# A change to a kernel

A Trainium2 kernel in raw Bass. Each change is traced through the code before it is run; then its result is given, and at the end why.

## The inputs

From the reference program:

~~~python
kernel_name = 'mk_vit_tower_d2_tok_img768_r4_ec25e6'
~~~

The reference program's inputs, by name, type and shape:

~~~text
x: float32 [16, 3, 96, 96]
L0_tok_ln1_g: float32 [768]
L0_tok_ln1_b: float32 [768]
L0_tok_W: float32 [768, 192]
L0_tok_b: float32 [192]
L0_tok_ln2_g: float32 [192]
L0_tok_ln2_b: float32 [192]
L0_tok_cls_token: float32 [192]
L0_tok_pos_embed: float32 [1, 37, 192]
L0_attn_log_slope: float32 [12]
L0_attn_Wq: float32 [192, 192]
L0_attn_Wk: float32 [192, 192]
L0_attn_Wv: float32 [192, 192]
L0_attn_Wo: float32 [192, 192]
L0_attn_Wg1: float32 [192, 16]
L0_attn_Wg2: float32 [16, 192]
L0_attn_ln_w: float32 [192]
L0_attn_ln_b: float32 [192]
L0_ffn_norm1_w: float32 [192]
L0_ffn_w_qkv: float32 [192, 1152]
L0_ffn_w_out: float32 [768, 192]
L0_ffn_norm2_w: float32 [192]
L0_ffn_w_router: float32 [192, 16]
L0_ffn_w_gate_up: float32 [16, 192, 768]
L0_ffn_w_down: float32 [16, 384, 192]
L1_attn_w_qkv: float32 [576, 192]
L1_attn_g_qkv: float32 [192]
L1_attn_w_proj: float32 [192, 192]
L1_attn_g_proj: float32 [192]
L1_ffn_gate_weight: float32 [8, 192]
L1_ffn_gate_bias: float32 [8]
L1_ffn_w1: float32 [8, 128, 192]
L1_ffn_w2: float32 [8, 192, 128]
L1_ffn_w3: float32 [8, 128, 192]
L1_ffn_sw1: float32 [128, 192]
L1_ffn_sw2: float32 [192, 128]
L1_ffn_sw3: float32 [128, 192]
~~~

## The kernel

This version passes the check below. Parts that the changes do not touch are left out, as marked.

~~~python
from contextlib import ExitStack
import numpy as np
import concourse.bass as bass
from concourse import mybir
ALU = mybir.AluOpType
ACT = mybir.ActivationFunctionType
AX = mybir.AxisListType
F32 = mybir.dt.float32
BF16 = mybir.dt.bfloat16
U32 = mybir.dt.uint32
IMAGES = 16
PATCHES = 36
SEQ = PATCHES + 1
PER_TILE = 3
ROWS = PER_TILE * SEQ
TILES = -(-IMAGES // PER_TILE)
GROUP = 3
# ... lines 18 to 23 stand in the diff
PCH = PD // 128
HEADS = 12
HD1 = E // HEADS
HD2 = 64
KV = 3
REP = HEADS // KV
EXPERTS0, FF0 = 16, 384
EXPERTS1, FF1 = 8, 128
# ... lines 32 to 34 left out
BLOCK = 128
ASSIGNED = 2 * TOKENS
BLOCKS = (ASSIGNED + EXPERTS0 * (BLOCK - 1)) // BLOCK
OVERFLOW = BLOCKS - EXPERTS0
MORE = -(-TOKENS // BLOCK) - 1
SLOTS = BLOCKS * BLOCK
STAGES = {"first": range(EXPERTS0 + 3), "late": range(EXPERTS0 + 3, BLOCKS)}
# ... lines 42 to 46 left out
CONST_AT = {}
# ... lines 48 to 61 left out
def live_cols(g):
    return min(COLS, TOKENS - g * COLS)
# ... lines 64 to 70 left out
def vit_tower(nc, consts, patches, w_patch, ln1_gb, rows_e, pos_rows, cls_rows, slopes, wqk1, wv1, wo1, wg1, wg2,
              norm_cols, wqk2, wv2, wout2, wrouter0, w_gate_up, w_down, w_tern, g_tern, w_gate1, gate_bias,
              w13, w2, out):
    with ExitStack() as ctx:
        S = Semaphores(nc, ctx)
# ... lines 76 to 86 stand in the diff
        wg1_sb = sb("wg1_sb", [KH, 2, KH])
        wg2_sb = sb("wg2_sb", [KH, 3, 128])
        ncol_sb = sb("norm_cols_sb", [KH, 2, 2])
        wqk2_sb = sb("wqk2_sb", [KH, 2, 8, 128])
        wv2_sb = sb("wv2_sb", [KH, 2, E])
# ... lines 92 to 100 stand in the diff
            return c_sb[0:rows, at:at + width]
        ident = const("ident")
        decay = sb("decay", [ROWS, 4, 3, ROWS])
# ... lines 104 to 113 left out
        area_a = sb("area_a", [128, TILES * PD])
        area_b = sb("area_b", [128, PCH * TILES * ROWS])
        area_c = sb("area_c", [128, 8 * TILES * ROWS])
        area_d = sb("area_d", [128, 12 * COLS])
        def part(area, at, rows, pattern, **sizes):
            n = 1
# ... lines 120 to 126 stand in the diff
        stats = sb("stats", [ROWS, TILES, 2, 6])
        mv = sb("mean_var", [ROWS, NORMS, TILES, 2])
        ve = sb("var_eps", [ROWS, NORMS, TILES])
# ... lines 130 to 137 left out
        qk1 = part(area_c, 0, 128, "a m n", a=2, m=3, n=TILES * ROWS)
        v1 = part(area_d, 0, ROWS, "t n", t=TILES, n=E)
        v1_wide = area_d[0:ROWS, 0:TILES * E + HD1]
        g1_t = part(area_d, TILES * E + HD1, KH, "n", n=TILES * ROWS)
        gate1, o1_c = (part(area_a, n * 3 * TILES * ROWS, 128, "m n", m=3, n=TILES * ROWS) for n in range(2))
        o_rows = sb("o_rows", [ROWS, TILES, E])
        PB = 3
        area_e = sb("area_e", [128, 2 * PB * HEADS * ROWS])
# ... lines 146 to 152 stand in the diff
        raw, rsin, rcos = (part(area_d, 4 * n * COLS, 128, "s b n", s=2, b=2, n=COLS) for n in range(3))
        qk2 = part(area_c, 0, 128, "m n", m=8, n=TILES * ROWS)
        v2 = sb("v2", [ROWS, TILES, KV, HD2])
        nmax = sb("nmax", [ROWS, TILES, HEADS])
        rsum = sb("rsum", [ROWS, TILES, HEADS])
# ... lines 158 to 164 left out
        slot_id, slot_tmp, slot_blank, source_u, dest_u = (
            part(area_d, TILES * BLOCK + 4 * TILES * BLOCKS + n * BLOCKS, 128, "n", n=BLOCKS) for n in range(5))
# ... lines 167 to 182 left out
        XB, YB = 4, 3
        xb = part(area_c, 0, 128, "s n", s=XB, n=E)
        xb_t = part(area_c, XB * E, KH, "s c n", s=2, c=2, n=BLOCK)
# ... lines 186 to 193 stand in the diff
            BF16).rearrange("p (k a n) -> p k a n", k=2 * TILES, a=2)
        silu_buf = part(area_c, 0, 128, "s n", s=2, n=TOKENS)
        hid = part(area_c, 2 * TOKENS, 128, "s c n", s=2, c=3, n=TOKENS)
# ... lines 197 to 199 left out
        q_int_t = area_d[0:KH, 4 * COLS:6 * COLS].bitcast(BF16).rearrange("p (c n) -> p c n", c=2)
        qa = y0
        qb = z0
        diag = part(area_d, 6 * COLS + TILES * HEADS * (HD1 + 1) + 32, ROWS, "s n", s=2, n=ROWS)
        dq = area_d[:, 0:TILES * ROWS]
        qk3 = qk1
        v3 = part(area_d, 6 * COLS, ROWS, "t h n", t=TILES, h=HEADS, n=HD1 + 1)
        v3_wide = part(area_d, 6 * COLS, ROWS, "n", n=TILES * HEADS * (HD1 + 1) + 32)
        o3_c = part(area_b, (EXPERTS1 + 1) * E, 128, "s n", s=2, n=COLS)
        o3 = o_rows
        comb1 = rt[5][:, :, 0:EXPERTS1]
# ... lines 211 to 215 left out
        def group_tiles(g):
            return range(g * GROUP, (g + 1) * GROUP)
        def gt(g):
            return slice(g * GROUP, (g + 1) * GROUP)
        def gcols(g, n=COLS):
            return slice(g * COLS, g * COLS + n)
        def on_tiles(ap, n=GROUP):
            return ap.unsqueeze(1).to_broadcast([ap.shape[0], n, ap.shape[1]])
        def along(ap, n):
            return ap.unsqueeze(2).to_broadcast([ap.shape[0], ap.shape[1], n])
        slot_of = {}
        ring = {"uses": 0, "freed": [[] for _ in range(RING)]}
        def take(pe, key, *freed_by):
# ... lines 229 to 231 left out
            ring["freed"][n] = list(freed_by)
            ring["uses"] += 1
            slot_of[key] = psum[n]
# ... lines 235 to 240 stand in the diff
        block = ctx.enter_context(nc.Block())
        @block.tensor
        def _(pe):
            mm, tr = nc.tensor.matmul, nc.tensor.transpose
            def rows_to_columns(src, g, key, ready, *freed_by):
                slot = take(pe, key, *freed_by)
                for c in range(2):
                    for i, t in enumerate(group_tiles(g)):
                        last = tr(slot[0:KH, c, i * ROWS:(i + 1) * ROWS], src[:, t, c * KH:(c + 1) * KH],
                                  ident[0:ROWS, 0:ROWS])
                last.then_inc(S[ready], 1)
            def project_rows(lhs, w, g, key, ready, *freed_by):
                slot = take(pe, key, *freed_by)
                for i, t in enumerate(group_tiles(g)):
                    for c in range(2):
# ... lines 256 to 262 stand in the diff
                    freed = ([("patch_t_dve", u + 1), ("patch_t_act", u + 1)] if g == 0
                             else [("patch_t_act", PCH // 2 + 2 * (u + 1))])
                    slot = take(pe, ("patch_t", g, u), *freed)
                    for b in range(2):
                        c = 2 * u + b
                        for i, t in enumerate(group_tiles(g)):
                            last = tr(slot[:, b, i * ROWS:(i + 1) * ROWS], patch_x[:, t, c * 128:(c + 1) * 128],
                                      ident[0:ROWS, 0:ROWS])
                    last.then_inc(S["patch_turned"], 1)
                pe.wait_ge(S["w_patch_loaded"], 16)
                pe.wait_ge(S["patch_t_dve"], PCH // 2)
                pe.wait_ge(S["patch_t_act"], PCH // 2 + g * PCH)
                slot = take(pe, ("embed", g), ("embed_biased", g + 1))
                for i, t in enumerate(group_tiles(g)):
                    for c in range(PCH):
                        last = mm(by_tile(slot)[:, i, :], patch_t[:, c, tile_cols(t)], wp_sb[:, c, :],
# ... lines 279 to 284 stand in the diff
                pe.wait_ge(S["x_t_ready"], g + 1)
                for m in range(3):
                    slot = take(pe, ("qk1", g, m), ("qk1_silu", 3 * g + m + 1))
                    for b in range(2):
                        for c in range(2):
                            last = mm(slot[:, b, 0:COLS], wqk1_sb[:, c, b, m, :], x_t[:, c, gcols(g)],
# ... lines 291 to 294 left out
                for c in range(2):
                    last = mm(slot[0:KH, 0, 0:COLS], wg1_sb[:, c, :], x_t[:, c, gcols(g)], start=(c == 0), stop=(c == 1))
                last.then_inc(S["g1_done"], 1)
                pe.wait_ge(S["g1_copied"], g + 1)
                for u, parts in enumerate(((0, 1), (2,))):
                    slot = take(pe, ("gate1", g, u), ("gate1_tanh", 2 * g + u + 1))
                    for b, m in enumerate(parts):
                        last = mm(slot[:, b, 0:COLS], wg2_sb[:, m, :], g1_t[:, gcols(g)], start=True, stop=True)
# ... lines 303 to 312 left out
            def decay_values(t):
                slot = take(pe, ("decay_out", t), ("o1_gated", t + 1))
                pe.wait_ge(S["energy_decayed"], 2 * t + 2)
                for m in range(3):
                    for j in range(4):
                        at = t * E + (4 * m + j) * HD1
# ... lines 319 to 331 left out
            for t in range(TILES):
                pe.wait_ge(S["qk1_silu"], 3 * (t // GROUP) + 3)
# ... lines 334 to 355 left out
            for g in range(GROUPS):
                pe.wait_ge(S["x_normed"], 2 + g + 1)
# ... lines 358 to 411 left out
            for t in range(TILES):
                pe.wait_ge(S["qk2_rotated"], 4 * (t // GROUP) + 4)
                pe.wait_ge(S["v2_copied"], t // GROUP + 1)
# ... lines 415 to 424 left out
            for g in range(GROUPS):
                pe.wait_ge(S["x_normed"], 4 + g + 1)
# ... lines 427 to 437 left out
            def feed_down(n, down, pieces, hidden_after):
                for g in range(GROUPS):
                    slot = take(pe, ("down", n, g), ("ff_added", GROUPS * n + g + 1))
                    pe.wait_ge(S["ff_hidden"], hidden_after)
                    for i, t in enumerate(group_tiles(g)):
                        rows = min(ROWS, TOKENS - t * ROWS)
# ... lines 444 to 450 left out
            for t in range(TILES):
                rows = min(ROWS, TOKENS - t * ROWS)
# ... lines 453 to 457 left out
            for k in range(2):
                for t in range(TILES):
                    rows = min(ROWS, TOKENS - t * ROWS)
# ... lines 461 to 467 left out
            def run_blocks(when):
# ... lines 469 to 475 left out
                def block_up(n):
# ... lines 477 to 479 left out
                    for gate_or_up in range(2):
                        for m in range(FF0 // 128):
                            at = gate_or_up * FF0 + m * 128
# ... lines 483 to 519 left out
            def project_ints(g):
# ... lines 521 to 529 left out
                for m in range(3):
                    slot = take(pe, ("qk3", g, m), ("k3_scaled", 3 * g + m + 1), ("q3_copied", 3 * g + m + 1))
                    for b in range(2):
                        for c in range(2):
                            at = b * 384 + m * 128
# ... lines 535 to 551 left out
            def attend3(t):
# ... lines 553 to 556 left out
                for m in range(3):
                    for j in range(4):
                        p = 3 * j + m
                        at = (t * HEADS + 4 * m + j) * (HD1 + 1)
# ... lines 561 to 570 left out
            for t in range(TILES):
                if t == 1:
                    project_ints(1)
                pe.wait_ge(S["k3_scaled"], 3 * (t // GROUP) + 3)
                pe.wait_ge(S["q3_copied"], 3 * (t // GROUP) + 3)
                pe.wait_ge(S["v3_scaled"], t // GROUP + 1)
# ... lines 577 to 596 left out
            pe.wait_ge(S["w_ff1_loaded"], 80)
# ... lines 598 to 601 left out
            for g in range(GROUPS):
                pe.wait_ge(S["x_normed"], 6 + g + 1)
                rows_to_columns(xn, g, ("x4_t", g), "x_turned", ("x_t_ready", 4 + g + 1))
                if not shared:
                    shared = [take(pe, ("ff", 0, part), ("ff_silu" if part == 0 else "ff_hidden", 1)) for part in range(2)]
                pe.wait_ge(S["x_t_ready"], 4 + g + 1)
                for part in range(2):
                    for c in range(2):
                        last = mm(shared[part][:, g, 0:live_cols(g)], w13(0)(c, part), x_t[:, c, gcols(g, live_cols(g))],
# ... lines 611 to 615 left out
            for n in range(1, EXPERTS1 + 2):
                if n <= EXPERTS1:
                    feed_up(n, w13(n), x_t)
                feed_down(n - 1, w2_sb[:, order[n - 1]].unsqueeze(1), 1, n)
        @block.sync
# ... lines 621 to 635 stand in the diff
            load(wg1_sb[:], wg1, "w_attn1_loaded")
            load(wg2_sb[:], wg2, "w_attn1_loaded")
            load(ncol_sb[:], norm_cols, "norm_cols_loaded")
            load(wqk2_sb[:], wqk2.rearrange("(c p) m n -> p c m n", p=KH), "w_attn2_loaded")
            load(wv2_sb[:], wv2.rearrange("(c p) n -> p c n", p=KH), "w_attn2_loaded")
# ... lines 641 to 649 stand in the diff
                if n < len(STAGES[when]):
                    if n >= UP_SLOTS:
                        sp.wait_ge(S[f"{when}_up"], 2 * (n - UP_SLOTS + 1))
                    load(wgu_sb[:, n % UP_SLOTS], w_gate_up[expert_of(STAGES[when][n])].rearrange("(c p) n -> p c n", p=KH),
                         f"{when}_up_loaded{n % UP_SLOTS}")
            def load_down(when, n):
                if n < len(STAGES[when]):
                    if n >= DOWN_SLOTS:
                        sp.wait_ge(S[f"{when}_down"], n - DOWN_SLOTS + 1)
                    load(wdn_sb[:, n % DOWN_SLOTS], w_down[expert_of(STAGES[when][n])].rearrange("(c p) n -> p c n", p=128),
# ... lines 660 to 664 left out
            def stream_blocks(when):
                for n in range(len(STAGES[when])):
                    load_up(when, n + UP_SLOTS)
# ... lines 668 to 677 stand in the diff
            stream_blocks("first")
            for n in range(YB):
                sp.wait_ge(S[f"first_stored{n}"], 16 * len(STAGES["first"][n::YB]))
            with sp.If(late):
                first_weights("late")
# ... lines 683 to 706 stand in the diff
                pool.wait_ge(S["norm_var"], nth(norm, g))
                nc.gpsimd.tensor_tensor(rstd[:, norm, gt(g)], ve[:, norm, gt(g)], half_neg[:, gt(g)],
                                        ALU.pow).then_inc(S["norm_rstd"], 1)
# ... lines 710 to 717 left out
            pool.wait_ge(S["rows_loaded"], 48)
            pool.wait_ge(S["consts_loaded"], 16)
            patch_row = const("is_patch", ROWS)
            nc.gpsimd.tensor_tensor(gm_rows[:], re_sb[:, 1, :], patch_row.to_broadcast([ROWS, E]), ALU.mult)
            nc.gpsimd.tensor_tensor(add_rows[:], re_sb[:, 2, :], patch_row.to_broadcast([ROWS, E]),
                                    ALU.mult).then_inc(S["embed_rows"], 1)
            pool.wait_ge(S["embed_rows"], 1)
            nc.gpsimd.tensor_tensor(add_rows[:], add_rows[:], pos_sb[:], ALU.add).then_inc(S["embed_rows"], 1)
            pool.wait_ge(S["embed_rows"], 2)
            nc.gpsimd.tensor_tensor(add_rows[:], add_rows[:], cls_sb[:], ALU.add).then_inc(S["embed_rows"], 1)
            nc.gpsimd.tensor_copy(causal_bf[:], const("causal", ROWS))
            nc.gpsimd.tensor_copy(block_bf[:], const("block", ROWS))
            nc.gpsimd.tensor_copy(before_bf[:], const("before"))
            nc.gpsimd.tensor_copy(ident_bf[:], ident).then_inc(S["masks_made"], 1)
# ... lines 732 to 760 left out
            def route_blocks(when):
                blocks = STAGES[when]
                def gather(n):
                    if n < len(blocks):
                        if n >= XB:
                            pool.wait_ge(S[f"{when}_turned"], n - XB + 1)
                        nc.gpsimd.indirect_dma_start(
                            xb[:, n % XB, :], None, xs_dram,
# ... lines 769 to 772 left out
                for n in range(len(blocks)):
                    gather(n + XB)
                    pool.wait_ge(S[f"{when}_out"], n + 1)
# ... lines 776 to 782 stand in the diff
            with pool.If(late):
                route_blocks("late")
# ... lines 785 to 790 left out
        def _(act):
            fn = nc.scalar.activation
            act.wait_ge(S["ln1_loaded"], 16)
            for g in range(GROUPS):
                for u in range(PCH // 2):
                    act.wait_ge(S["patch_turned"], 3 * g + u + 1)
                    for b in ((1,) if g == 0 else (0, 1)):
                        c = 2 * u + b
                        fn(patch_t[:, c, gcols(g)], slot_of[("patch_t", g, u)][:, b, 0:COLS], ACT.Identity,
                           scale=ln1_sb[:, 0, c:c + 1], bias=ln1_sb[:, 1, c:c + 1]).then_inc(S["patch_t_act"], 1)
            act.wait_ge(S["consts_loaded"], 16)
            act.wait_ge(S["slopes_loaded"], 16)
# ... lines 803 to 805 left out
            def columns(key, turned, n, g, dst, ready):
                act.wait_ge(S[turned], n)
                fn(dst[:, :, gcols(g)], slot_of[key][0:KH, :, 0:COLS], ACT.Copy).then_inc(S[ready], 1)
            for g in range(GROUPS):
                columns(("x0_t", g), "x_turned", g + 1, g, x_t, "x_t_ready")
                for m in range(3):
                    act.wait_ge(S["qk1_done"], 3 * g + m + 1)
                    fn(qk1[:, :, m, gcols(g)], slot_of[("qk1", g, m)][:, :, 0:COLS], ACT.Silu).then_inc(S["qk1_silu"], 1)
# ... lines 814 to 816 left out
                fn(g1_t[:, gcols(g)], slot_of[("g1", g)][0:KH, 0, 0:COLS], ACT.Copy).then_inc(S["g1_copied"], 1)
# ... lines 818 to 822 left out
            for g in range(GROUPS):
# ... lines 824 to 828 left out
                for u in range(4):
# ... lines 830 to 834 left out
                    fn(raw[:, n % 2], slot_of[("qk2", g, u)][:, :, 0:COLS], ACT.Copy).then_inc(S["qk2_raw"], 1)
# ... lines 836 to 840 left out
            def exps(n, unit, heads, src):
# ... lines 842 to 844 left out
                for i in range(heads):
                    at = 8 * unit + i
# ... lines 847 to 920 left out
            def scales_and_queries(g):
                int_columns(g, g)
                act.wait_ge(S["dq_done"], 3 * g + 3)
                fn(dq[:, gcols(g)], slot_of[("dq", g)][:, 0, 0:COLS], ACT.Copy).then_inc(S["dq_ready"], 1)
                for m in range(3):
                    act.wait_ge(S["qk3_done"], 3 * g + m + 1)
                    fn(qk3[:, 0, m, gcols(g)], slot_of[("qk3", g, m)][:, 0, 0:COLS], ACT.Copy).then_inc(S["q3_copied"], 1)
            def columns3(t):
# ... lines 929 to 931 left out
                fn(o3_c[:, t % 2, :], slot_of[("attend3", t)][:, 0, 0:COLS], ACT.Copy).then_inc(S["o3_columns"], 1)
# ... lines 933 to 952 left out
            for g in range(GROUPS):
                act.wait_ge(S["logits1_done"], g + 1)
                fn(lg[:, gt(g), 0:EXPERTS1], by_tile(slot_of[("logits1", g)], EXPERTS1),
# ... lines 956 to 961 stand in the diff
            link = {"n": 0}
            def after(ins):
# ... lines 964 to 966 left out
            def statistics(norm, g, src, square=False, pieces=1, rms=None, plain=True, begun=0):
                width = src.shape[2] // pieces
                for i, t in enumerate(group_tiles(g)):
# ... lines 970 to 974 left out
                for t in group_tiles(g):
# ... lines 976 to 997 left out
            dve.wait_ge(S["patch_loaded0"], 16 * GROUP)
            statistics(LN_PATCH, 0, patch_x[:, gt(0), :], pieces=2)
            dve.wait_ge(S["patch_loaded1"], 16 * GROUP)
            for p in range(2):
                v.bn_stats(stats[:, GROUP, p, :], patch_x[:, GROUP, p * PD // 2:(p + 1) * PD // 2])
            normalise(LN_PATCH, 0, patch_x[:, gt(0), :], patch_x[:, gt(0), :]).then_inc(S["patch_normed"], 1)
            statistics(LN_PATCH, 1, patch_x[:, gt(1), :], pieces=2, begun=1)
            normalise(LN_PATCH, 1, patch_x[:, gt(1), :], patch_x[:, gt(1), :]).then_inc(S["patch_normed"], 1)
# ... lines 1006 to 1012 left out
            dve.wait_ge(S["rows_loaded"], 48)
            for g in range(GROUPS):
# ... lines 1015 to 1026 left out
                normalise(LN_H0, g, xn[:, gt(g), :], h[0][:, gt(g), :]).then_inc(S["x_normed"], 1)
# ... lines 1028 to 1030 left out
            v.tensor_tensor(flat, flat, on_tiles(keep, HEADS), ALU.mult).then_inc(S["decay_ready"], 1)
            dve.wait_ge(S["decay_ready"], 1)
            def gated(t):
                dve.wait_ge(S["decay_out_done"], t + 1)
                dve.wait_ge(S["gate1_tanh"], 2 * (t // GROUP) + 2)
# ... lines 1036 to 1059 left out
            def gqa_rows(g):
                normalise(LN_H1, g, xn[:, gt(g), :], h[1][:, gt(g), :], rms=RMS_GQA).then_inc(S["x_normed"], 1)
# ... lines 1062 to 1099 left out
            def negative_max(n, unit, src, per):
                dve.wait_ge(S["score_done"], 2 * n + unit + 1)
                at = (8 if n < TILES else 6) * unit
# ... lines 1103 to 1126 left out
            for g in range(GROUPS):
# ... lines 1128 to 1132 left out
                normalise(RMS_MOE, g, xr[:, gt(g), 0:E], hh[:, gt(g), :], centre=False).then_inc(S["x_normed"], 1)
# ... lines 1134 to 1178 left out
            after(v.tensor_scalar(slot_tile[:, 0, :], slot_12, (BLOCK - 1) / 2, 1.0 / BLOCK, ALU.subtract, ALU.mult))
            after(v.tensor_scalar(slot_tile[:, 0, :], slot_tile[:, 0, :], MAGIC, None, ALU.add))
            after(v.tensor_scalar(slot_tile[:, 1, :], slot_tile[:, 0, :], MAGIC, float(BLOCK), ALU.subtract, ALU.mult))
            v.tensor_tensor(slot_tile[:, 2, :], slot_12, slot_tile[:, 1, :], ALU.subtract)
            def spread(ap, n):
                return ap.unsqueeze(2).to_broadcast([ROWS, 2 * TILES, n])
            after(v.tensor_tensor(in_block[:], on_tiles(const("block_at", ROWS), 2 * TILES),
                                  spread(slot_tile[:, 1, :], BLOCKS), ALU.is_equal))
            v.tensor_tensor(at_position[:], on_tiles(const("position", ROWS), 2 * TILES),
                            spread(slot_tile[:, 2, :], BLOCK), ALU.is_equal)
            v.tensor_tensor(block_id[:, :, 0, :], in_block[:], spread(const("id_high", ROWS), BLOCKS), ALU.mult)
            v.tensor_tensor(block_id[:, :, 1, :], in_block[:], spread(const("id_low", ROWS), BLOCKS),
                            ALU.mult).then_inc(S["slots_found"], 1)
            dve.wait_ge(S["slot_ids_done"], 1)
# ... lines 1193 to 1199 stand in the diff
            v.scalar_tensor_tensor(dest_u[:], slot_id[:], 1.0, slot_blank[:], ALU.subtract,
                                   ALU.add).then_inc(S["slots_ready"], 1)
            dve.wait_ge(S["router_exp"], 1)
# ... lines 1203 to 1206 left out
            dve.wait_ge(S["g_tern_loaded"], 16)
# ... lines 1208 to 1223 left out
            def run_blocks(when):
                blocks = STAGES[when]
                for n in range(len(blocks) + 1):
                    if n < len(blocks):
# ... lines 1228 to 1231 left out
                        v.tensor_tensor(hid_t[:, n % 2].rearrange("p c n -> p (c n)"), sb_silu[:, n % 2, :],
                                        slot_of[(when, "up", n)][:, 1, 0:3 * BLOCK], ALU.mult).then_inc(S[f"{when}_hidden"], 1)
# ... lines 1234 to 1255 left out
            def add_expert(n, dst, weight):
                for g in range(GROUPS):
                    dve.wait_ge(S["ff_down"], GROUPS * n + g + 1)
                    for i, t in enumerate(group_tiles(g)):
                        rows = min(ROWS, TOKENS - t * ROWS)
                        last = v.scalar_tensor_tensor(dst[0:rows, t, :], by_tile(slot_of[("down", n, g)], rows=rows)[:, i, :],
                                                      weight(t, rows), dst[0:rows, t, :], ALU.mult, ALU.add)
                    last.then_inc(S["ff_added"], 1)
            def gained(g, norm, src, gain, centre):
                for i, t in enumerate(group_tiles(g)):
                    if centre:
                        last = v.scalar_tensor_tensor(qa[:, t, :], src[:, i, :], mv[:, norm, t, 0:1], gt_sb[:, gain, :],
                                                      ALU.subtract, ALU.mult)
                    else:
                        last = v.tensor_tensor(qa[:, t, :], src[:, i, :], gt_sb[:, gain, :], ALU.mult)
                after(last)
                return v.tensor_reduce(amax[:, gt(g), 0:1], qa[:, gt(g), :], AX.X, ALU.max, apply_absolute_value=True)
            def quantise(g, n, scale):
# ... lines 1274 to 1279 left out
                for t in group_tiles(g):
                    last = v.tensor_scalar(qb[:, t, :], qa[:, t, :], amax[:, t, 2:3], 127.0, ALU.mult, ALU.min)
                after(last)
# ... lines 1283 to 1289 stand in the diff
                        last = v.scalar_tensor_tensor(h[2][0:rows, t, :], yg[0:rows, k, t, :], pair_w[0:rows, k, t:t + 1],
                                                      h[2][0:rows, t, :], ALU.mult, ALU.add)
# ... lines 1292 to 1294 left out
            def quantised_rows(g):
# ... lines 1296 to 1298 left out
                for t in group_tiles(g):
                    if t >= 2:
                        dve.wait_ge(S["dq_done"], t - 1)
                    v.tensor_scalar(diag[:, t % 2, :], ident[0:ROWS, 0:ROWS], amax[:, t, 3:4], None,
# ... lines 1303 to 1373 left out
            normalise(LN_H3, 0, xn[:, gt(0), :], h[3][:, gt(0), :]).then_inc(S["x_normed"], 1)
            h3_rows(1)
            normalise(LN_H3, 1, xn[:, gt(1), :], h[3][:, gt(1), :]).then_inc(S["x_normed"], 1)
            hidden(0, 0, 0)
            dve.wait_ge(S["w_ff1_loaded"], 80)
# ... lines 1379 to 1409 left out
            for n in range(1, EXPERTS1 + 2):
# ... lines 1411 to 1414 left out
                else:
                    dve.wait_ge(S["ff_added"], GROUPS * (n - 1))
                    add_expert(n - 1, h[3], lambda t, rows: comb1[0:rows, t, n - 2:n - 1])
def constants():
    c = np.zeros((128, CONST_WIDTH), np.float32)
    def put(name, value):
        at, width = CONST_AT[name]
        c[:value.shape[0], at:at + width] = value.reshape(value.shape[0], width)
    put("ident", np.eye(128))
    n = np.arange(128)
    put("swap", np.eye(128)[n ^ 1])
    r = np.arange(ROWS)
    same = r[:, None] // SEQ == r[None, :] // SEQ
    back = r[:, None] - r[None, :]
    put("causal", np.where(same & (back >= 0), 0.0, MASKED))
    put("block", np.where(same, 0.0, MASKED))
    put("ahead", np.where(same & (back <= 0), -back, 0))
    put("keep", 0.5 * (same & (back <= 0)))
    put("is_patch", (r % SEQ > 0).astype(np.float32)[:, None])
    put("before", np.triu(np.ones((128, 128)), 1))
    e = np.arange(EXPERTS0)
    put("is_one", np.ones((128, EXPERTS0)))
    put("own_slot", np.broadcast_to(BLOCK * e, (128, EXPERTS0)))
    put("over_slot", np.broadcast_to(BLOCK * (EXPERTS0 - 1 - e), (128, EXPERTS0)))
    put("steps", np.broadcast_to(BLOCK * (1 + np.arange(MORE)), (128, MORE)))
# ... lines 1440 to 1450 stand in the diff
    sign = np.where(n % 2 == 0, -1.0, 1.0)[:, None]
    share = np.array([HD2 ** -0.5, 1.0])[None, :, None]
    put("cos", np.cos(angle)[:, None, :] * share)
    put("sin", (sign * np.sin(angle))[:, None, :] * share)
    return c
_OUT = (IMAGES, SEQ, E)
def kernel(**inputs):
# ... lines 1458 to 1460 left out
    x = a["x"].reshape(IMAGES, 3, 6, 16, 6, 16).transpose(0, 2, 4, 1, 3, 5).reshape(IMAGES, PATCHES, PD)
    patches = np.zeros((TILES * PER_TILE, SEQ, PD), np.float32)
    patches[:IMAGES, 1:] = x
    def channels_first(w):
        return w.reshape(16, 16, 3, -1).transpose(2, 0, 1, 3).reshape(PD, -1)
    ln1 = np.stack([channels_first(a["L0_tok_ln1_g"])[:, 0], channels_first(a["L0_tok_ln1_b"])[:, 0]])
# ... lines 1467 to 1472 stand in the diff
        return p.reshape(w.shape[0], 3, 128)
    qkv2 = a["L0_ffn_w_qkv"].reshape(E, HEADS + 2 * KV, HD2)
    pair_heads = [(0, 4), (1, 5), (2, 6), (3, 7), (8, 9), (10, 11), (12, 13), (14, 14)]
    wqk2 = np.stack([np.concatenate([qkv2[:, p], qkv2[:, q]], axis=1) for p, q in pair_heads], axis=1)
    row_heads = [0, 4, 1, 5, 2, 6, 3, 7, 8, 9, 10, 11]
# ... lines 1478 to 1490 stand in the diff
        "wg1": np.pad(a["L0_attn_Wg1"], ((0, 0), (0, KH - 16))).reshape(2, KH, KH).transpose(1, 0, 2),
        "wg2": np.pad(padded_heads(a["L0_attn_Wg2"]), ((0, KH - 16), (0, 0), (0, 0))),
        "norm_cols": np.stack([a["L0_ffn_norm1_w"], a["L0_ffn_norm2_w"]]).reshape(2, 2, KH).transpose(2, 1, 0),
        "wqk2": wqk2,
        "wv2": qkv2[:, HEADS + KV:].reshape(E, E),
        "wout2": a["L0_ffn_w_out"].reshape(HEADS, HD2, E)[row_heads].reshape(HEADS * HD2, E),
        "wrouter0": a["L0_ffn_w_router"],
        "w_gate_up": a["L0_ffn_w_gate_up"],
# ... lines 1499 to 1507 stand in the diff
    }
    nc = _bacc.Bacc("TRN2", target_bir_lowering=False, num_devices=1)
    args = []
    for name, value in arrays.items():
        arrays[name] = value = np.ascontiguousarray(value)
        args.append(nc.dram_tensor(name, value.shape, mybir.dt.from_np(value.dtype), kind="ExternalInput").ap())
    out = nc.dram_tensor("out", (TOKENS, E), F32, kind="ExternalOutput").ap()
    vit_tower(nc, *args, out)
    r = _run(nc, [arrays], core_ids=[0])
    return r.results[0]["out"].reshape(_OUT)
~~~

## The check

Each version is built for the chip and then run in the instruction-level simulator with its race detector on. The run must end, and the outputs must be finite and agree with the reference within bounds. A version can fail by a data race, a semaphore race, a deadlock, NaN or inf, wrong values, a read of memory that it has not written, or a refusal by the build. The simulator fills memory that was never written with NaN and refuses most reads of bytes that still belong to an earlier tile.

## Change 1, to the kernel above

~~~diff
--- before.py
+++ after.py
@@ -18,6 +18,8 @@
 GROUPS = TILES // GROUP
 COLS = GROUP * ROWS
 TOKENS = IMAGES * SEQ
+PITCH = 112
+PADDED = TILES * PITCH
 E = 192
 KH = E // 2
 PD = 768
@@ -76,11 +78,13 @@
         def sb(name, shape, dt=F32):
             return ctx.enter_context(nc.sbuf_tensor(name, shape, dt))
         c_sb = sb("consts_sb", [128, CONST_WIDTH])
-        xs_dram = nc.dram_tensor("xs_dram", (TOKENS, E), F32, kind="Internal").ap()
-        ys_dram = nc.dram_tensor("ys_dram", (2 * TOKENS + SLOTS, E), F32, kind="Internal").ap()
+        xs_dram = nc.dram_tensor("xs_dram", (PADDED, E), F32, kind="Internal").ap()
+        ys_dram = nc.dram_tensor("ys_dram", (2 * PADDED + SLOTS, E), F32, kind="Internal").ap()
         ln1_sb = sb("ln1_gb_sb", [128, 2, PCH])
-        re_sb = sb("rows_e_sb", [ROWS, 5, E])
-        slope_sb = sb("slope_sb", [ROWS, HEADS])
+        re_all = sb("rows_e_sb", [PITCH, 5, E])
+        re_sb = re_all[0:ROWS]
+        slope_all = sb("slope_sb", [PITCH, HEADS])
+        slope_sb = slope_all[0:ROWS]
         wqk1_sb = sb("wqk1_sb", [KH, 2, 2, 3, 128])
         wv1_sb = sb("wv1_sb", [KH, 2, E])
         wo1_sb = sb("wo1_sb", [128, 3, E])
@@ -92,9 +96,11 @@
         wout2_sb = sb("wout2_sb", [128, 6, E])
         wr0_sb = sb("wr0_sb", [KH, 2, EXPERTS0])
         wt_sb = sb("w_tern_sb", [KH, 2, 5 * E + E])
-        gt_sb = sb("g_tern_sb", [ROWS, 2, E])
+        gt_all = sb("g_tern_sb", [PITCH, 2, E])
+        gt_sb = gt_all[0:ROWS]
         wr1_sb = sb("wr1_sb", [KH, 2, EXPERTS1])
-        gb_sb = sb("gate_bias_sb", [ROWS, EXPERTS1])
+        gb_all = sb("gate_bias_sb", [PITCH, EXPERTS1])
+        gb_sb = gb_all[0:ROWS]
         UP_SLOTS, DOWN_SLOTS = 3, 4
         def const(name, rows=128):
             at, width = CONST_AT[name]
@@ -120,7 +126,8 @@
             for size in sizes.values():
                 n *= size
             return area[0:rows, at:at + n].rearrange(f"rows ({pattern}) -> rows {pattern}", **sizes)
-        patch_x = part(area_a, 0, ROWS, "t n", t=TILES, n=PD)
+        patch_all = part(area_a, 0, PITCH, "t n", t=TILES, n=PD)
+        patch_x = patch_all[0:ROWS]
         w13_sb = part(area_a, 0, KH, "c e n", c=2, e=EXPERTS1 + 1, n=2 * FF1)
         patch_t = part(area_b, 0, 128, "c n", c=PCH, n=TILES * ROWS)
         w2_sb = part(area_b, 0, FF1, "e n", e=EXPERTS1 + 1, n=E)
@@ -146,7 +153,9 @@
         p_buf = part(area_e, 0, ROWS, "s p n", s=PB, p=HEADS, n=ROWS)
         pt_buf = part(area_e, PB * HEADS * ROWS, ROWS, "s p n", s=PB, p=HEADS, n=ROWS)
         wp_sb = part(area_e, 0, 128, "c n", c=PCH, n=E)
-        pos_sb, cls_sb, gm_rows, add_rows = (area_e[0:ROWS, (PCH + n) * E:(PCH + n + 1) * E] for n in range(4))
+        pos_all, cls_all = (area_e[0:PITCH, (PCH + n) * E:(PCH + n + 1) * E] for n in range(2))
+        pos_sb, cls_sb = pos_all[0:ROWS], cls_all[0:ROWS]
+        gm_rows, add_rows = (area_e[0:ROWS, (PCH + n) * E:(PCH + n + 1) * E] for n in (2, 3))
         wgu_sb = part(area_e, 0, KH, "s c n", s=UP_SLOTS, c=2, n=2 * FF0)
         wdn_sb = part(area_e, UP_SLOTS * 4 * FF0, 128, "s c n", s=DOWN_SLOTS, c=3, n=E)
         x2 = y0
@@ -186,8 +195,10 @@
         sb_silu = part(area_c, XB * E + 512, 128, "s n", s=2, n=FF0)
         hid_t = part(area_c, XB * E + 512 + 2 * FF0, 128, "s c n", s=2, c=3, n=BLOCK)
         yb = part(area_c, XB * E + 512 + 4 * FF0, 128, "s n", s=YB, n=E)
-        yg = part(area_c, 8 * TILES * ROWS - 2 * TILES * E, ROWS, "k t n", k=2, t=TILES, n=E)
-        xr = part(area_d, 2 * TILES * E, ROWS, "t n", t=TILES, n=E)
+        yg_all = part(area_c, 8 * TILES * ROWS - 2 * TILES * E, PITCH, "k t n", k=2, t=TILES, n=E)
+        yg = yg_all[0:ROWS]
+        xr_all = part(area_d, 2 * TILES * E, PITCH, "t n", t=TILES, n=E)
+        xr = xr_all[0:ROWS]
         at_position = area_d[0:ROWS, 0:TILES * BLOCK].bitcast(BF16).rearrange("p (k n) -> p k n", k=2 * TILES)
         in_block = part(area_d, TILES * BLOCK, ROWS, "k n", k=2 * TILES, n=BLOCKS)
         block_id = area_d[0:ROWS, TILES * BLOCK + 2 * TILES * BLOCKS:TILES * BLOCK + 4 * TILES * BLOCKS].bitcast(
@@ -235,6 +246,11 @@
             return psum[n]
         def nth(norm, g):
             return NORM_ORDER.index((norm, g)) + 1
+        WHOLE = [min(GROUP, TOKENS // ROWS - g * GROUP) for g in range(GROUPS)]
+        WHOLE_ROWS = TOKENS // ROWS * ROWS
+        def whole_tiles(g):
+            at = g * COLS
+            return out[at:at + WHOLE[g] * ROWS, :].rearrange("(t p) n -> p t n", p=ROWS)
         def late_needed(engine):
             used = engine.value_load(used_u[0:1, 0:1], min_val=0, max_val=OVERFLOW)
             return used > len(STAGES["first"]) - EXPERTS0
@@ -256,7 +272,7 @@
                         last = mm(by_tile(slot, w.shape[2])[:, i, :], lhs[:, c, tile_cols(t)], w[:, c, :],
                                   start=(c == 0), stop=(c == 1))
                 last.then_inc(S[ready], 1)
-            pe.wait_ge(S["consts_loaded"], 16)
+            pe.wait_ge(S["ident_loaded"], 16)
             for g in range(GROUPS):
                 pe.wait_ge(S["patch_normed"], g + 1)
                 for u in range(PCH // 2):
@@ -279,6 +295,7 @@
                                   start=(c == 0), stop=(c == PCH - 1))
                 last.then_inc(S["embed_done"], 1)
             pe.wait_ge(S["w_attn1_loaded"], 80)
+            pe.wait_ge(S["consts_loaded"], 16)
             for g in range(GROUPS):
                 pe.wait_ge(S["x_normed"], g + 1)
                 rows_to_columns(xn, g, ("x0_t", g), "x_turned", ("x_t_ready", g + 1))
@@ -621,15 +638,18 @@
         def _(sp):
             def load(dst, src, sem):
                 sp.dma_start(dst, src).then_inc(S[sem], 16)
-            for t in range(TILES):
-                load(patch_x[:, t, :], patches[t], f"patch_loaded{t // GROUP}")
-            load(c_sb[:], consts, "consts_loaded")
+            for t in group_tiles(0):
+                load(patch_all[:, t, :], patches[t], "patch_loaded0")
+            load(ident, consts[:, 0:128], "ident_loaded")
             load(ln1_sb[:], ln1_gb, "ln1_loaded")
+            for t in group_tiles(1):
+                load(patch_all[:, t, :], patches[t], "patch_loaded1")
             load(wp_sb[:], w_patch.rearrange("(c p) e -> p c e", p=128), "w_patch_loaded")
-            load(re_sb[:], rows_e.unsqueeze(0).to_broadcast([ROWS, 5, E]), "rows_loaded")
-            load(pos_sb[:], pos_rows, "rows_loaded")
-            load(cls_sb[:], cls_rows, "rows_loaded")
-            load(slope_sb[:], slopes.unsqueeze(0).to_broadcast([ROWS, HEADS]), "slopes_loaded")
+            load(re_all[:], rows_e, "rows_loaded")
+            load(pos_all, pos_rows, "rows_loaded")
+            load(cls_all, cls_rows, "rows_loaded")
+            load(c_sb[:, 128:], consts[:, 128:], "consts_loaded")
+            load(slope_all[:], slopes, "slopes_loaded")
             load(wqk1_sb[:], wqk1.rearrange("(c p) a m n -> p c a m n", p=KH), "w_attn1_loaded")
             load(wv1_sb[:], wv1.rearrange("(c p) n -> p c n", p=KH), "w_attn1_loaded")
             load(wo1_sb[:], wo1, "w_attn1_loaded")
@@ -641,9 +661,15 @@
             load(wout2_sb[:], wout2.rearrange("(c p) n -> p c n", p=128), "w_attn2_loaded")
             load(wr0_sb[:], wrouter0.rearrange("(c p) n -> p c n", p=KH), "w_attn2_loaded")
             load(wt_sb[:], w_tern.rearrange("(c p) n -> p c n", p=KH), "w_tern_loaded")
-            load(gt_sb[:], g_tern.unsqueeze(0).to_broadcast([ROWS, 2, E]), "g_tern_loaded")
+            load(gt_all[:], g_tern, "g_tern_loaded")
             load(wr1_sb[:], w_gate1.rearrange("(c p) n -> p c n", p=KH), "w_ff1_loaded")
-            load(gb_sb[:], gate_bias.unsqueeze(0).to_broadcast([ROWS, EXPERTS1]), "w_ff1_loaded")
+            load(gb_all[:], gate_bias, "w_ff1_loaded")
+            tail = (TILES - 1) * PITCH + TOKENS - (TILES - 1) * ROWS
+            for k in range(2):
+                rows = ys_dram[k * PADDED + tail:(k + 1) * PADDED, :]
+                load(rows, patches[TILES - 1, PITCH - rows.shape[0]:, 0:E], "ys_blanked")
+                edges = ys_dram[k * PADDED:k * PADDED + tail // PITCH * PITCH, :].rearrange("(t p) n -> t p n", p=PITCH)
+                load(edges[:, ROWS, :], patches[0:TILES - 1, ROWS, 0:E], "ys_blanked")
             def expert_of(b):
                 return b if b < EXPERTS0 else overflow_expert[b - EXPERTS0]
             def load_up(when, n):
@@ -668,10 +694,10 @@
                     load_down(when, n + UP_SLOTS)
             sp.wait_ge(S["attended"], TILES)
             first_weights("first")
-            for t in range(TILES):
-                rows = min(ROWS, TOKENS - t * ROWS)
-                sp.wait_ge(S["x_normed"], 4 + t // GROUP + 1)
-                sp.dma_start(xs_dram[t * ROWS:t * ROWS + rows, :], xr[0:rows, t, :]).then_inc(S["rows_out"], 16)
+            for g in range(GROUPS):
+                sp.wait_ge(S["x_normed"], 4 + g + 1)
+                rows = xs_dram[g * GROUP * PITCH:(g + 1) * GROUP * PITCH, :]
+                sp.dma_start(rows.rearrange("(t p) n -> p t n", p=PITCH), xr_all[:, gt(g), :]).then_inc(S["rows_out"], 16)
             sp.wait_ge(S["slots_ready"], 1)
             late = late_needed(sp)
             overflow_expert = [sp.value_load(over_u[0:1, n:n + 1], min_val=0, max_val=EXPERTS0 - 1) for n in range(OVERFLOW)]
@@ -683,24 +709,20 @@
                 stream_blocks("late")
                 for n in range(YB):
                     sp.wait_ge(S[f"late_stored{n}"], 16 * len(STAGES["late"][n::YB]))
-            for g in range(GROUPS):
-                whole = [t for t in group_tiles(g) if (t + 1) * ROWS <= TOKENS]
+            sp.wait_ge(S["ys_blanked"], 64)
+            for g in range(GROUPS):
                 for k in range(2):
-                    at = k * TOKENS + whole[0] * ROWS
-                    load(yg[:, k, whole[0]:whole[-1] + 1, :],
-                         ys_dram[at:at + len(whole) * ROWS, :].rearrange("(t p) n -> p t n", p=ROWS), f"tokens_back{g}")
-                    if len(whole) < GROUP:
-                        rows = TOKENS - (whole[-1] + 1) * ROWS
-                        load(yg[0:rows, k, whole[-1] + 1, :], ys_dram[(k + 1) * TOKENS - rows:(k + 1) * TOKENS, :],
-                             f"tokens_back{g}")
+                    at = k * PADDED + g * GROUP * PITCH
+                    load(yg_all[:, k, gt(g), :],
+                         ys_dram[at:at + GROUP * PITCH, :].rearrange("(t p) n -> p t n", p=PITCH), f"tokens_back{g}")
             for c in range(2):
                 load(w13_sb[:, c], w13.rearrange("e (c p) n -> c p e n", p=KH)[c], "w_ff1_loaded")
             load(w2_sb[:], w2.rearrange("e p n -> p e n"), "w_ff1_loaded")
-            for t in range(TILES):
-                rows = min(ROWS, TOKENS - t * ROWS)
-                sp.wait_ge(S["ff_added"], GROUPS * (EXPERTS1 + 1) - (GROUPS - 1 - t // GROUP))
-                sp.dma_start(out[t * ROWS:t * ROWS + rows, :], h[3][0:rows, t, :]).then_inc(S["stored"], 16)
-            sp.wait_ge(S["stored"], 16 * TILES)
+            for g in range(GROUPS):
+                sp.wait_ge(S["ff_added"], GROUPS * (EXPERTS1 + 1) - (GROUPS - 1 - g))
+                for p, q in ((0, 96), (96, ROWS)):
+                    sp.dma_start(whole_tiles(g)[p:q], h[3][p:q, g * GROUP:g * GROUP + WHOLE[g], :]).then_inc(S["stored"], 16)
+            sp.wait_ge(S["stored"], 16 * (2 * GROUPS + 2))
         @block.gpsimd
         def _(pool):
             def power(norm, g):
@@ -776,7 +798,7 @@
                     nc.gpsimd.indirect_dma_start(
                         ys_dram, bass.IndirectOffsetOnAxis(ap=dest_u[:, blocks[n]:blocks[n] + 1], axis=0),
                         yb[:, n % YB, :], None).then_inc(S[f"{when}_stored{n % YB}"], 16)
-            pool.wait_ge(S["rows_out"], 16 * TILES)
+            pool.wait_ge(S["rows_out"], 16 * GROUPS)
             pool.wait_ge(S["slots_ready"], 1)
             late = late_needed(pool)
             route_blocks("first")
@@ -956,6 +978,10 @@
                    ACT.Sigmoid).then_inc(S["logits1_sigmoid"], 1)
             for n in range(1, EXPERTS1 + 1):
                 silu(n)
+            act.wait_ge(S["ff_added"], GROUPS * (EXPERTS1 + 1))
+            rest = out[WHOLE_ROWS:TOKENS, :]
+            for p, q in ((0, 32), (32, TOKENS - WHOLE_ROWS)):
+                act.dma_start(rest[p:q], h[3][p:q, TILES - 1, :]).then_inc(S["stored"], 16)
         @block.vector
         def _(dve):
             v = nc.vector
@@ -1193,7 +1219,7 @@
             ids = slot_of["slot_ids"]
             after(v.tensor_copy(slot_tmp[:], ids[:, 0, BLOCKS:2 * BLOCKS]))
             after(v.tensor_tensor(slot_id[:], ids[:, 0, 0:BLOCKS], slot_tmp[:], ALU.add))
-            v.tensor_scalar(slot_tmp[:], slot_id[:], TOKENS + 0.5, float(TOKENS), ALU.is_gt, ALU.mult)
+            v.tensor_scalar(slot_tmp[:], slot_id[:], PADDED + 0.5, float(PADDED), ALU.is_gt, ALU.mult)
             after(v.scalar_tensor_tensor(slot_blank[:], slot_id[:], 0.5, const("spare"), ALU.is_lt, ALU.mult))
             after(v.scalar_tensor_tensor(slot_tmp[:], slot_id[:], 1.0, slot_tmp[:], ALU.subtract, ALU.subtract))
             v.tensor_scalar(source_u[:], slot_tmp[:], 0.0, None, ALU.max)
@@ -1283,7 +1309,7 @@
                 after(v.tensor_scalar(qb[:, gt(g), :], qb[:, gt(g), :], -128.0, MAGIC, ALU.max, ALU.add))
                 v.tensor_scalar(q_int[:, gt(g), :], qb[:, gt(g), :], MAGIC, None, ALU.subtract).then_inc(S["quantised"], 1)
             def h2_rows(g):
-                dve.wait_ge(S[f"tokens_back{g}"], 32 if g == 0 else 64)
+                dve.wait_ge(S[f"tokens_back{g}"], 32)
                 for k in range(2):
                     for t in group_tiles(g):
                         rows = min(ROWS, TOKENS - t * ROWS)
@@ -1440,11 +1466,11 @@
     put("block_no", np.broadcast_to(np.arange(OVERFLOW), (128, OVERFLOW)))
     put("position", np.broadcast_to(np.arange(BLOCK), (128, BLOCK)))
     put("block_at", np.broadcast_to(BLOCK * np.arange(BLOCKS), (128, BLOCKS)))
-    ids = 1 + TOKENS * np.arange(2)[None, :, None] + ROWS * np.arange(TILES)[None, None, :] + n[:, None, None]
+    ids = 1 + PADDED * np.arange(2)[None, :, None] + PITCH * np.arange(TILES)[None, None, :] + n[:, None, None]
     ids = ids.reshape(128, 2 * TILES)
     put("id_high", ids // 8 * 8)
     put("id_low", ids % 8)
-    put("spare", 1 + 2 * TOKENS + BLOCK * np.arange(BLOCKS)[None, :] + n[:, None])
+    put("spare", 1 + 2 * PADDED + BLOCK * np.arange(BLOCKS)[None, :] + n[:, None])
     put("iota", np.broadcast_to(np.arange(EXPERTS0, dtype=np.float32), (128, EXPERTS0)))
     inverse = (1.0 / np.float32(10000.0) ** (np.arange(0, HD2, 2, dtype=np.float32) / np.float32(HD2))).astype(np.float32)
     angle = np.arange(SEQ, dtype=np.float32)[None, :] * inverse[(n % HD2) // 2][:, None]
@@ -1467,6 +1493,8 @@
     pos = a["L0_tok_pos_embed"][0]
     cls_rows = np.zeros((PER_TILE, SEQ, E), np.float32)
     cls_rows[:, 0] = a["L0_tok_cls_token"]
+    def on_rows(w):
+        return np.broadcast_to(w, (PITCH,) + w.shape)
     def padded_heads(w):
         p = np.zeros((w.shape[0], HEADS, 32), np.float32)
         p[:, :, :HD1] = w.reshape(w.shape[0], HEADS, HD1)
@@ -1478,13 +1506,14 @@
     qkv3 = a["L1_attn_w_qkv"].T
     arrays = {
         "consts": constants(),
-        "patches": patches.reshape(TILES, ROWS, PD),
+        "patches": np.pad(patches.reshape(TILES, ROWS, PD), ((0, 0), (0, PITCH - ROWS), (0, 0))),
         "w_patch": channels_first(a["L0_tok_W"]),
         "ln1_gb": ln1.reshape(2, PCH, 128).transpose(2, 0, 1),
-        "rows_e": np.stack([a["L0_tok_b"], a["L0_tok_ln2_g"], a["L0_tok_ln2_b"], a["L0_attn_ln_w"], a["L0_attn_ln_b"]]),
-        "pos_rows": np.concatenate([pos] * PER_TILE),
-        "cls_rows": cls_rows.reshape(ROWS, E),
-        "slopes": a["L0_attn_log_slope"],
+        "rows_e": on_rows(np.stack([a["L0_tok_b"], a["L0_tok_ln2_g"], a["L0_tok_ln2_b"], a["L0_attn_ln_w"],
+                                    a["L0_attn_ln_b"]])),
+        "pos_rows": np.pad(np.concatenate([pos] * PER_TILE), ((0, PITCH - ROWS), (0, 0))),
+        "cls_rows": np.pad(cls_rows.reshape(ROWS, E), ((0, PITCH - ROWS), (0, 0))),
+        "slopes": on_rows(a["L0_attn_log_slope"]),
         "wqk1": np.stack([padded_heads(a["L0_attn_Wq"]), padded_heads(a["L0_attn_Wk"])], axis=1),
         "wv1": a["L0_attn_Wv"],
         "wo1": padded_heads(a["L0_attn_Wo"].T).transpose(2, 1, 0),
@@ -1499,9 +1528,9 @@
         "w_down": a["L0_ffn_w_down"],
         "w_tern": np.concatenate([padded_heads(qkv3[:, :E]).reshape(E, 384), padded_heads(qkv3[:, E:2 * E]).reshape(E, 384),
                                   qkv3[:, 2 * E:], a["L1_attn_w_proj"].T], axis=1),
-        "g_tern": np.stack([a["L1_attn_g_qkv"], a["L1_attn_g_proj"]]),
+        "g_tern": on_rows(np.stack([a["L1_attn_g_qkv"], a["L1_attn_g_proj"]])),
         "w_gate1": a["L1_ffn_gate_weight"].T,
-        "gate_bias": a["L1_ffn_gate_bias"],
+        "gate_bias": on_rows(a["L1_ffn_gate_bias"]),
         "w13": np.concatenate([np.concatenate([a["L1_ffn_w1"], a["L1_ffn_sw1"][None]]).transpose(0, 2, 1),
                                np.concatenate([a["L1_ffn_w3"], a["L1_ffn_sw3"][None]]).transpose(0, 2, 1)], axis=2),
         "w2": np.concatenate([a["L1_ffn_w2"], a["L1_ffn_sw2"][None]]).transpose(0, 2, 1),
~~~

### Trace

1. The diff, hunk by hunk.
 - Constants: `PITCH = 112`, `PADDED = 672`. Here ROWS = 111, TILES = 6, GROUPS = 2, TOKENS = 592, BLOCKS = 25, SLOTS = 3200.
 - `xs_dram` has 672 rows and `ys_dram` 2*672 + 3200 = 4544. `re_all`, `slope_all`, `gt_all`, `gb_all`, `patch_all`, `pos_all`, `cls_all`, `yg_all` and `xr_all` have 112 partitions; the old names are `[0:ROWS]` views.
 - `WHOLE`, `WHOLE_ROWS` and `whole_tiles` are new.
 - PE: the first wait becomes `ident_loaded`; `consts_loaded` moves after `w_attn1_loaded`.
 - SP: ident is loaded apart from `c_sb[:, 128:]`; host-broadcast arrays replace broadcast loads; four `ys_blanked` loads; group-wise `xs_dram` stores, `tokens_back` loads and output stores.
 - Pool: `rows_out` target 32. ACT: two output stores. DVE: PADDED in the slot decode, `tokens_back` 32. Host: ids, spare, padding.

2. Slot numbers. `ids = 1 + 672*k + 112*t + n`. The last real token, t = 5 and n = 36, gives 597 for k = 0 and 1269 for k = 1. The test `PADDED + 0.5` separates 597 from 673. The source, id - 1 - 672k, lies in 0..596, inside `xs_dram`. `id_high` is a multiple of 8 up to 1360 = 170*8, so bf16 holds it exactly. Spare gives destinations 1344 + 128b + n, at most 4543 of 4544. The numbering is consistent.

3. Is every byte that the `yg_all` loads read written? They read all 1344 rows. `tail` = 560 + 592 - 555 = 597, so `rows` has 75 rows, and the source `patches[5, 37:, 0:E]` also has 75, padding zeros. `edges[:, ROWS, :]` covers row 111 of tiles 0..4, five rows, for each k. The scatter writes the token rows. The blanks make 4*16 = 64, matching `sp.wait_ge(S["ys_blanked"], 64)`, which stands before the loads. Could the blanks collide with the scatter? Destinations are token rows or rows from 1344 up, so the two sets are disjoint.

4. Row 111 of `xr_all`. `normalise` writes partitions 0..110 only, while the store reads 112. The cells are `area_d` columns 2304..3455. `rsin` spans 1332..2663 and `rcos` 2664..3995, both on 128 partitions and in use at the earlier rotation, so the row has an owner that wrote before. The instructions that fill those two are left out. The slot arrays end at 1493, below 2304, so no printed write lands on that row during the store.

5. `yg_all`, columns 3024..5327 of `area_c`, overlaps `yb` (2816..3391). SP waits for all `first_stored`/`late_stored` counts before loading. Later users of these columns follow `tokens_back`, which the same DMAs raise; row 111 adds nothing unordered. Two loads per group make 32, as `h2_rows` now waits.

6. Counts. `rows_out`: two DMAs, 32, matches `16 * GROUPS`. `w_ff1_loaded`: wr1, gb, two w13 and w2 make 80. `stored`: SP issues 2*2 and ACT 2, so 96 = 16*(2*2+2). `WHOLE` = [3, 2]; group 1 stores rows 333..554; ACT stores 555..591 as 32 + 5 partitions from tile 5. ACT waits `ff_added` 18, and the last `add_expert` brings it to 18. SP for group 0 waits 17, by which time that group's last add is done.

7. Shapes and legality. The host arrays have 112 rows everywhere: patches, pos and cls padded, rows_e, slopes, g_tern and gate_bias through `on_rows`. ACT may issue a plain DMA. `pos_all` and `cls_all` stay at (PCH+0)*E and (PCH+1)*E, and `gm_rows`, `add_rows` keep n = 2, 3. `load(ident, consts[:, 0:128])` needs ident at column 0; the table is left out, and `put("ident", ...)` comes first.

8. Who waits for ident? Before, one DMA filled `c_sb` and one semaphore covered it. Now ident has `ident_loaded` and the rest `consts_loaded`. PE waits `ident_loaded` before its first transpose. PE's other constants come after the moved `consts_loaded`. DVE's printed ident use, `diag`, comes long after PE's matmuls that depended on ident, so it is ordered transitively.

9. Pool: `nc.gpsimd.tensor_copy(ident_bf[:], ident).then_inc(S["masks_made"], 1)`. Its printed waits are `rows_loaded` 48, `consts_loaded` 16 and its own `embed_rows`. None is raised by the ident DMA. Does issue order help? SP issues ident before the consts remainder, but the Trainium skill's DMA page states that completion is not FIFO per issuing engine; a later DMA's full semaphore says nothing about an earlier one.

10. Can a transitive chain close it? Pool would need an earlier wait on something that follows PE's `ident_loaded`. Its `power` waits `norm_var`; for the patch norm that comes from DVE statistics over `patch_x`, which wait `patch_loaded0/1` only. The next norm follows the embedding, behind PE. Whether a power for it stands in lines 710 to 717 is not visible; `gm_rows` and `add_rows` are made after those lines and feed that later normalisation, which suggests the embedding powers come afterwards. On the printed lines nothing orders the ident write before the Pool read.

11. Correction to a possible reading of step 8: ACT's `consts_loaded` wait is not affected, since its printed uses need no ident. `ident_bf` on Pool is the only exposed reader found. Whether the detector credits queue order is unknown, and the skill's rule denies that order.

12. Weighing. Slot arithmetic, blanking, counts and padded rows all close. The open place is the Pool copy of ident, which lost its covering wait when the load was split. Forecast: a data race between the ident DMA's write of `c_sb[:, 0:128]` and Pool's read for `ident_bf`; the residual chance of passing rests on unseen Pool lines that might wait on a PE-derived event.

Verdict before the run: it fails with a data race (chance of passing: 42 in 100).

### Result

The version passed the check. It also gave the right result on a Trainium2 chip.

## Why change 1 passed

A near version produced NaN or inf:

~~~text
NonfiniteError: ys_dram has 576 nan elements, 0.8928571428571428%
~~~

From that version to this one:

~~~diff
--- before.py
+++ after.py
@@ -665,4 +665,10 @@
             load(wr1_sb[:], w_gate1.rearrange("(c p) n -> p c n", p=KH), "w_ff1_loaded")
             load(gb_all[:], gate_bias, "w_ff1_loaded")
+            tail = (TILES - 1) * PITCH + TOKENS - (TILES - 1) * ROWS
+            for k in range(2):
+                rows = ys_dram[k * PADDED + tail:(k + 1) * PADDED, :]
+                load(rows, patches[TILES - 1, PITCH - rows.shape[0]:, 0:E], "ys_blanked")
+                edges = ys_dram[k * PADDED:k * PADDED + tail // PITCH * PITCH, :].rearrange("(t p) n -> t p n", p=PITCH)
+                load(edges[:, ROWS, :], patches[0:TILES - 1, ROWS, 0:E], "ys_blanked")
             def expert_of(b):
                 return b if b < EXPERTS0 else overflow_expert[b - EXPERTS0]
@@ -704,4 +710,5 @@
                 for n in range(YB):
                     sp.wait_ge(S[f"late_stored{n}"], 16 * len(STAGES["late"][n::YB]))
+            sp.wait_ge(S["ys_blanked"], 64)
             for g in range(GROUPS):
                 for k in range(2):
~~~

The riskiest access is the new load `load(yg_all[:, k, gt(g), :], ...)`. It reads 336 whole rows of `ys_dram` per group and half, while the scatter writes only token rows and spare rows from 1344 up. Each pitch of 112 leaves row 111 with no token, and rows 597 to 671 of each half hold none either.

The four `ys_blanked` loads write exactly those rows. The `edges[:, ROWS, :]` loads give row 111 of tiles 0 to 4, and `tail` = 597 gives the last 75 rows. Their sources are host zeros: row 111 of each tile comes from `np.pad`, and rows 37 to 110 of `patches[5]` are the empty images left by `np.zeros`. `sp.wait_ge(S["ys_blanked"], 64)` stands before the first load.

The near version lacked these lines and that wait. Its message fits the group 0 load: rows 111, 223 and 335 make 3 * 192 = 576 elements, and 576 of 336 * 192 = 64512 is 0.892857%. The message names only `ys_dram`; group 0 with k = 0 as the first load is likely from the loop order. The rule that never-written memory is NaN comes from the stated check.

Nothing computes on partition 111 through `yg`, so the fault is in what the DMA reads.

The trace in hindsight. Step 9 went wrong: "a later DMA's full semaphore says nothing about an earlier one". The skill page says that of a later k = 1 DMA beside an earlier k = 16 one. It also says that a semaphore increment lands only after every earlier write from that SDMA engine.

The engine counts were not checked. `load(ident, consts[:, 0:128], "ident_loaded")` and `load(c_sb[:, 128:], consts[:, 128:], "consts_loaded")` both have 128 partitions outermost on both sides, so k = 16 for each. SP issues ident first, so `consts_loaded` at 16 covers ident's writes on all 16 engines. That orders the Pool copy to `ident_bf`. The run does not show whether the simulator credits this order or another wait.

Step 10 guessed where the powers stand, and its last sentence, that nothing printed orders the ident write before the Pool read, falls with step 9, as does the forecast in step 12. The one fault that the trace named, this race, is not in the passing version. Step 3 had closed the real risk with right numbers.

To carry over. When one load is split over two semaphores on one HWDGE queue, work out k for both DMAs before calling a reader of the earlier part unordered. When rows are padded so that loads become whole, list the padding rows that no scatter writes.
